# A change to a kernel

A Trainium2 kernel in raw Bass. Each change is traced through the code before it is run; then its result is given, and at the end why.

## The inputs

The reference program's inputs, by name, type and shape:

~~~text
x: float32 [32, 64, 128]
ctx_1024: float32 [32, 64, 128]
fside_BxSx3_0: float32 [32, 64, 3]
L0_attn_gain: float32 []
L0_attn_w_q: float32 [128, 128]
L0_attn_w_k: float32 [128, 128]
L0_attn_w_v: float32 [128, 128]
L0_attn_w_o: float32 [128, 128]
L0_xattn_Wq: float32 [128, 128]
L0_xattn_bq: float32 [128]
L0_xattn_Wk: float32 [128, 128]
L0_xattn_bk: float32 [128]
L0_xattn_Wv: float32 [128, 128]
L0_xattn_bv: float32 [128]
L0_xattn_Wo: float32 [128, 128]
L0_xattn_bo: float32 [128]
L0_ffn_w_gate: int32 [384, 128]
L0_ffn_w_up: int32 [384, 128]
L0_ffn_w_down: int32 [128, 384]
L1_attn_w_q: float32 [128, 128]
L1_attn_s_q: float32 []
L1_attn_b_q: float32 [128]
L1_attn_w_k: float32 [128, 128]
L1_attn_s_k: float32 []
L1_attn_b_k: float32 [128]
L1_attn_w_v: float32 [128, 128]
L1_attn_s_v: float32 []
L1_attn_b_v: float32 [128]
L1_attn_w_o: float32 [128, 128]
L1_attn_s_o: float32 []
L1_attn_b_o: float32 [128]
L1_xattn_Wq: float32 [128, 128]
L1_xattn_bq: float32 [128]
L1_xattn_Wk: float32 [128, 128]
L1_xattn_bk: float32 [128]
L1_xattn_Wv: float32 [128, 128]
L1_xattn_bv: float32 [128]
L1_xattn_Wo: float32 [128, 128]
L1_xattn_bo: float32 [128]
L1_xattn_P: float32 [16, 16]
L1_ffn_w_gate: float32 [384, 128]
L1_ffn_w_up: float32 [384, 128]
L1_ffn_w_down: float32 [128, 384]
L2_attn_w_attn: float32 [128, 384]
L2_attn_w_proj: float32 [128, 128]
L2_xattn_ln_m_g: float32 [128]
L2_xattn_ln_m_b: float32 [128]
L2_xattn_ln_l_g: float32 [128]
L2_xattn_ln_l_b: float32 [128]
L2_xattn_Wq: float32 [128, 1024]
L2_xattn_Wkv: float32 [128, 2048]
L2_xattn_Wout: float32 [1024, 128]
L2_ffn_base_w: float32 [128, 128]
L2_ffn_base_b: float32 [128]
L2_ffn_lora_A: float32 [8, 128, 16]
L2_ffn_lora_B: float32 [8, 16, 128]
L2_ffn_router_w: float32 [8, 128]
L2_ffn_router_b: float32 [8]
L3_attn_Wq: float32 [128, 128]
L3_attn_Wk: float32 [128, 128]
L3_attn_Wv: float32 [128, 128]
L3_attn_conv_q: float32 [128, 4]
L3_attn_conv_k: float32 [128, 4]
L3_attn_conv_v: float32 [128, 4]
L3_attn_Wb: float32 [128, 4]
L3_attn_fir_s: float32 [128, 3]
L3_attn_fir_m: float32 [128, 15]
L3_attn_fir_l: float32 [128, 64]
L3_attn_gW1: float32 [2688, 256]
L3_attn_gb1: float32 [256]
L3_attn_gW2: float32 [256, 20]
L3_attn_gb2: float32 [20]
L3_attn_log_tau: float32 [4]
L3_attn_eps_logit: float32 [4, 5]
L3_attn_norm_w: float32 [32]
L3_attn_Wo: float32 [128, 128]
L3_xattn_Wq: float32 [128, 128]
L3_xattn_bq: float32 [128]
L3_xattn_Wk: float32 [128, 128]
L3_xattn_bk: float32 [128]
L3_xattn_Wv: float32 [128, 128]
L3_xattn_bv: float32 [128]
L3_xattn_Wo: float32 [128, 128]
L3_xattn_bo: float32 [128]
L3_ffn_router_w: float32 [128, 8]
L3_ffn_w1: float32 [8, 128, 128]
L3_ffn_w2: float32 [8, 128, 128]
L3_ffn_shared_gate_up: float32 [128, 256]
L3_ffn_shared_down: float32 [128, 128]
L3_ffn_shared_gate_w: float32 [128, 1]
~~~

## The kernel

This version passes the check below. Parts that the changes do not touch are left out, as marked.

~~~python
from contextlib import ExitStack
import numpy as np
import concourse.bass as bass
from concourse import mybir
ALU = mybir.AluOpType
ACT = mybir.ActivationFunctionType
AX = mybir.AxisListType.X
F32 = mybir.dt.float32
I32 = mybir.dt.int32
P = 128
SEQ = 64
B = 32
NTOK = B * SEQ
NT = NTOK // P
NS = 2
TS = 2
ST = TS * P
SQ = ST // SEQ
NITER = NT // (NS * TS)
H, HD = 16, 8
GR = 4
V9 = HD + 1
H2, D2 = 16, 64
KV2 = 2 * SEQ
HID = 384
NE = 8
RND = 1.5 * 2.0 ** 23
ARENA = 8704
LATENCY = 80.0
PERIODS = np.geomspace(0.01, 1.0, 4).astype(np.float32)
INV_FREQ = (2.0 * np.pi / PERIODS).astype(np.float32)
PI_A, PI_B = 6.28125, 0.0019340515136718750
PI_C = float(2 * np.pi - PI_A - PI_B)
def constants():
    i = np.arange(P)[:, None]
    j = np.arange(P)[None, :]
    c = {}
    c["ident"] = (i == j)
    c["fold"] = (i % SEQ == np.arange(SEQ)[None, :])
    c["causal"] = (i % SEQ <= j % SEQ)
    c["within"] = (i // SEQ == j // SEQ) & (i <= j)
    for m in (1, 2, 4, 8, 16, 32):
        c[f"up{m}"] = (i // (2 * m) == j // (2 * m)) & ((j // m) % 2 == 1) & ((i // m) % 2 == 0)
    c["blocks"] = (i // 32 == j // 32)
    c["ident32"] = (i % 32 == np.arange(32)[None, :])
    c["head_bias"] = np.where(i // HD == j // HD, 0.0, -1e30)
    c["parity"] = ((i // HD) % 2 == np.arange(2)[None, :])
    c["pair"] = ((i // (2 * HD)) % 2 == np.arange(2)[None, :])
    c["headsel"] = (i // 32 == np.arange(4)[None, :])
    d = np.arange(P) % HD
    rows = np.arange(8)[:, None]
    c["sin_sel"] = np.pad(np.where(rows == d % 4, np.where(d < 4, -1.0, 1.0), 0.0), ((0, P - 8), (0, 0)))
    c["cos_sel"] = np.pad((rows - 4 == d % 4) * 1.0, ((0, P - 8), (0, 0)))
    k = np.arange(156)[None, :]
    c["statsel"] = (k - 76 == i // 32)
    e = np.arange(NE)
    c["before"] = np.broadcast_to((e[None, :] < e[:, None]).reshape(1, NE * NE), (P, NE * NE))
    c["half_neg"] = np.full((P, 8), -0.5)
# ... lines 59 to 61 left out
    c["one_row"] = np.ones((P, P))
    return {n: np.ascontiguousarray(a, dtype=np.float32) for n, a in c.items()}
def offsets(widths):
    at, n = {}, 0
    for name, w in widths:
        at[name] = (n, w)
        n += w
    return at, n
CONST_W = [(n, a.shape[1]) for n, a in constants().items()]
A_W = [("L0a_gain", 1)] + [(f"L0x_{n}", w) for n, w in (("Wq", P), ("Wk", P), ("Wv", P), ("Wo", P), ("bq", 1),
       ("bk", 1), ("bv", 1), ("bo", P))] + \
      [(f"L1a_{n}", w) for n, w in (("Wq", P), ("Wk", P), ("Wv", P), ("Wo", P), ("bq", 1), ("bk", 1), ("bv", 1),
       ("bo", P), ("sq", 1), ("sk", 1), ("sv", 1), ("so", 1))] + \
      [(f"L1x_{n}", w) for n, w in (("Wq", P), ("Wk", P), ("Wv", P), ("Wo", P), ("bq", 1), ("bk", 1), ("bv", 1),
       ("bo", P), ("P", H))]
RAW_W = [("L0a_w", 4 * P), ("L1f_w", 9 * P)]
C_W = [("L2a_w", 3 * P), ("L2a_Wo", P), ("L2x_mg", 1), ("L2x_mb", 1), ("L2x_lg", 1), ("L2x_lb", 1),
# ... lines 79 to 82 left out
       ("L3x_Wq", P), ("L3x_Wk", P), ("L3x_Wv", P), ("L3x_Wo", P), ("L3x_bq", 1), ("L3x_bk", 1), ("L3x_bv", 1),
       ("L3x_bo", P), ("L3x_Wqp", P), ("L3x_Wkp", P), ("L3x_bqp", 1), ("L3x_bkp", 1),
       ("L3f_in", NE + 1), ("L3f_w1", NE * P), ("L3f_w2", NE * P), ("L3f_gu", 2 * P), ("L3f_down", P)]
NSTAT = 20 * 256
CONST, NCONST = offsets(CONST_W)
AW, NAW = offsets(A_W)
RAW, NRAW = offsets(RAW_W)
CW, NCW = offsets(C_W)
class Step:
    def __init__(self, queue, lane, after, fn, a, k):
        self.queue, self.lane, self.after, self.fn, self.a, self.k = queue, lane, after, fn, a, k
        self.counted, self.token, self.end, self.rest = False, None, 0.0, 0.0
        self.cost = queue.cost(fn, a)
class Queue:
    def __init__(self, eng, sem, fixed, per_column):
        self.eng, self.sem, self.n, self.known = eng, sem, 0, {}
        self.fixed, self.per_column = fixed, per_column
        self.recorder, self.pending = None, []
    def cost(self, fn, a):
        columns = max(int(np.prod(t.shape[1:])) for t in a if isinstance(t, bass.AP))
        return self.fixed + self.per_column * columns
    def put(self, fn, *a, **k):
        if self.recorder is None:
            return fn(*a, **k)
        step = Step(self, self.recorder.lane, self.pending, fn, a, k)
        self.pending = []
        self.recorder.steps.append(step)
        return step
    def mark(self, ins):
        if isinstance(ins, Step):
            ins.counted = True
            return ins
        self.n += 1
        ins.then_inc(self.sem, 1)
        return self, self.n
    def wait(self, *tokens):
        for t in tokens:
            if t is None:
                continue
            if self.recorder is not None:
                self.pending.append(t)
                continue
            q, n = t
            if self.known.get(q, 0) < n:
                self.eng.wait_ge(q.sem, n)
                self.known[q] = n
    def do(self, after, fn, *a, **k):
        self.wait(*after)
        return self.mark(self.put(fn, *a, **k))
    def matmul(self, *a, **k):
        return self.put(self.eng.matmul, *a, **k)
    def transpose(self, *a, **k):
        return self.put(self.eng.transpose, *a, **k)
    def reset(self):
        self.n, self.known = 0, {}
class Recorder:
    def __init__(self, queues):
        self.queues, self.steps, self.lane = queues, [], None
    def record(self, lane, work, *args):
        outer, self.lane = self.lane, lane
        for q in self.queues:
            q.recorder = self
        work(*args)
        self.lane = outer
        if outer is None:
            for q in self.queues:
                assert not q.pending
                q.recorder = None
    def flush(self):
        lines = {}
        for step in self.steps:
            lines.setdefault((step.lane, step.queue), []).append(step)
        before = {}
        for line in lines.values():
            before.update(zip(line[1:], line))
        for step in reversed(self.steps):
            step.rest += step.cost
            for t in step.after:
                t.rest = max(t.rest, step.rest + LATENCY)
            if step in before:
                before[step].rest = max(before[step].rest, step.rest)
        free = {q: 0.0 for q in self.queues}
        heads = {key: 0 for key in lines}
        while heads:
            best = None
            for (lane, q), n in heads.items():
                step = lines[lane, q][n]
                if any(t.token is None for t in step.after):
                    continue
                start = max([free[q]] + [t.end + LATENCY for t in step.after])
                rank = (start, -step.rest)
                if best is None or rank < best[0]:
                    best = rank, (lane, q), step
            (start, _), (lane, q), step = best
            step.end = free[q] = start + step.cost
            q.recorder = None
            q.wait(*[t.token for t in step.after])
            ins = step.fn(*step.a, **step.k)
            if step.counted:
                step.token = q.mark(ins)
            heads[lane, q] += 1
            if heads[lane, q] == len(lines[lane, q]):
                del heads[lane, q]
        self.steps = []
def bc(ap, axis, n):
    u = ap.unsqueeze(axis)
    shape = list(u.shape)
    shape[axis] = n
    return u.to_broadcast(shape)
def decoder(nc, x, ctx_in, coords, const_d, aw_d, raw_d, intw_d, cw_d, stat_d, out):
    es = ExitStack()
    with es:
        def sb(name, shape, dt=F32):
            return es.enter_context(nc.sbuf_tensor(name, shape, dt))
        X = sb("X", [P, NT, P])
        CT = sb("CT", [P, NTOK])
        CN = sb("CN", [P, NTOK])
        ROT = sb("ROT", [P, 2, NTOK])
        XT = ROT[:, 0, :]
        CC = sb("CC", [P, NCONST])
        WA = sb("WA", [P, NAW])
        WC = sb("WC", [P, NCW])
        L0A = sb("L0A", [P, 4, P])
        L0F = sb("L0F", [P, 9, P])
        L1F = sb("L1F", [P, 9, P])
        G1S = sb("G1S", [P, 256])
        AR = sb("AR", [P, NS, ARENA])
        MASKS = sb("MASKS", [P, 24])
        SM = sb("SM", [P, 64])
        PR5 = sb("PR5", [P, 44])
        PS = [es.enter_context(nc.psum_tensor(f"PS{s}", [P, 4, 512], F32)) for s in range(NS)]
        sems = [es.enter_context(nc.semaphore(f"s_{n}")) for n in ("pe", "act", "dve", "pool")]
        s_load = es.enter_context(nc.semaphore("s_load"))
        s_late = es.enter_context(nc.semaphore("s_late"))
        s_raw = es.enter_context(nc.semaphore("s_raw"))
        s_out = es.enter_context(nc.semaphore("s_out"))
        engines = ((nc.tensor, 0.0, 1.7), (nc.scalar, 200.0, 0.72), (nc.vector, 65.0, 1.05), (nc.gpsimd, 100.0, 2.2))
        pe, act, dve, pool = queues = [Queue(e, s, *price) for (e, *price), s in zip(engines, sems)]
        V, A, G, T = nc.vector, nc.scalar, nc.gpsimd, pe
        def sync_all():
            nc.all_engine_barrier(sems_to_clear=range(sems[0].num, sems[-1].num + 1))
            for q in queues:
                q.reset()
        def drain_all():
            last = [(q, q.n) for q in queues if q.n]
            for q in queues:
                q.wait(*last)
            nc.sync.wait_ge(sems[2], dve.n)
            sync_all()
        recorder = Recorder(queues)
        def cc(name):
            o, w = CONST[name]
            return CC[:, o:o + w]
        def wa(name):
            o, w = AW[name]
            return WA[:, o:o + w]
        def wc(name):
            o, w = CW[name]
            return WC[:, o:o + w]
        ident = cc("ident")
        flat = AR[:, :, :].rearrange("p s n -> p (s n)")
        raw = flat[:, 0:NRAW]
# ... lines 245 to 287 left out
        V.wait_ge(s_load, 32)
        nc.tensor.wait_ge(s_load, 32)
        G.wait_ge(s_load, 32)
        for e in (A, V, nc.tensor, G):
# ... lines 292 to 307 left out
        for k, (src, ready, dst) in enumerate([(ctok, None, CT)] * 4 + [(cnt, b2, CN)] * 4):
# ... lines 309 to 366 left out
        def mask_columns(o, w, name, scaled):
            for k, (bias, scale, mask) in enumerate((("bq", "sq", "parity"), ("bk", "sk", "pair"))):
                for h in range(2):
                    mk = cc(mask)[:, h:h + 1]
                    if scaled:
                        dve.do([], V.tensor_tensor, MASKS[:, o + 4 * k + 2 * h:o + 4 * k + 2 * h + 1], mk,
                               w(f"{name}_{scale}"), ALU.mult)
                    else:
                        dve.do([], V.tensor_copy, MASKS[:, o + 4 * k + 2 * h:o + 4 * k + 2 * h + 1], mk)
                    dve.do([], V.tensor_tensor, MASKS[:, o + 4 * k + 2 * h + 1:o + 4 * k + 2 * h + 2], mk,
                           w(f"{name}_{bias}"), ALU.mult)
# ... lines 378 to 380 left out
        def norm(st, ready):
# ... lines 382 to 395 left out
            st.normed = act.do([m], A.copy, st.xt[:, :], st.ps[:, 0, 0:ST])
        def values(st, src, ready, weight, bank):
            pe.wait(ready)
            w4 = weight.rearrange("p (r g n) -> p r g n", r=GR, g=2)
# ... lines 400 to 409 left out
            return t
        def softmax(st, scored, width, E, AT, scale):
            ps, exps, copies = st.ps, [], []
            for r in range(GR):
                n = 512 // width
                sc3 = ps[:, r, :].rearrange("p (a k) -> p a k", k=width)
                er = E[:, 512 * r:512 * r + 512]
                mx = st.sc[:, 64 + 8 * r:64 + 8 * r + n]
                a = dve.do([scored[r]], V.tensor_reduce, mx, sc3, AX, ALU.max)
                a = dve.do([a], V.tensor_tensor, er.rearrange("p (a k) -> p a k", k=width), sc3, bc(mx, 2, width),
                           ALU.subtract)
                exps.append(act.do([a], A.activation, er, er, ACT.Exp, scale=scale))
            for r in range(GR):
                pe.wait(exps[r])
                for n in range(4):
                    m = T.transpose(ps[:, r, n * P:(n + 1) * P], E[:, (4 * r + n) * P:(4 * r + n + 1) * P], ident)
                m = pe.mark(m)
                on, fn = ((act, A.copy), (dve, V.tensor_copy))[r % 2]
                copies.append(on.do([m], fn, AT[:, 512 * r:512 * r + 512], ps[:, r, :]))
            return copies
        def rsqrt(y, x_, tmp, ready):
            yi, xi = y.bitcast(I32), x_.bitcast(I32)
            a = dve.do([ready], V.tensor_scalar, yi, xi, 1, None, ALU.logical_shift_right)
            a = dve.do([a], V.tensor_scalar, yi, yi, -1, 0x5f3759df, ALU.mult, ALU.add)
            for _ in range(3):
                a = dve.do([a], V.tensor_tensor, tmp, y, x_, ALU.mult)
                a = dve.do([a], V.scalar_tensor_tensor, tmp, tmp, -0.5, y, ALU.mult, ALU.mult)
                a = dve.do([a], V.scalar_tensor_tensor, y, tmp, 1.5, y, ALU.add, ALU.mult)
            return a
        def weigh(st, AT, ready, v_ready, eps):
            pe.wait(v_ready, ready[0], ready[1])
            for r in range(GR):
                pe.wait(ready[r])
                for q in range(SQ):
                    o = ((q % 2) * GR + r) * 4 * V9
                    m = T.matmul(st.ps[:, q // 2, o:o + 4 * V9], lhsT=AT[:, (r * SQ + q) * P:(r * SQ + q + 1) * P],
                                 rhs=st.v2[:, q * GR + r, :], start=True, stop=True)
            m = pe.mark(m)
            rec = st.sc[:, 256:320].rearrange("p (b n c) -> p b n c", b=2, c=4)
            for b in range(2):
                o5 = st.ps[:, b, 0:8 * 4 * V9].rearrange("p (n c k) -> p n c k", c=4, k=V9)
                if eps:
                    a = dve.do([m], V.tensor_scalar, rec[:, b, :, :], o5[:, :, :, HD], eps, None, ALU.add)
                    a = dve.do([a], V.reciprocal, rec[:, b, :, :], rec[:, b, :, :])
                else:
                    a = dve.do([m], V.reciprocal, rec[:, b, :, :], o5[:, :, :, HD])
            for b in range(2):
                for h in range(2):
                    rows = slice(64 * h, 64 * h + 64)
                    o5 = st.ps[rows, b, 0:8 * 4 * V9].rearrange("p (n h g k) -> p n h g k", h=2, g=2, k=V9)
                    dst = st.on[rows, :, :].rearrange("p q (r g h d) -> p (q r) g h d", r=GR, g=2, h=2)
                    r4 = rec[rows, b, :, :].rearrange("p n (h g) -> p n h g", h=2)[:, :, h, :]
                    a = dve.do([a], V.tensor_tensor, dst[:, 8 * b:8 * b + 8, :, h, :], o5[:, :, h, :, 0:HD],
                               bc(r4, 3, HD), ALU.mult)
            st.weighed = a
# ... lines 465 to 483 left out
        def attention(st, name, w, src, masks=None, mix=None, rope=None, scale_v=1.0, scale_o=1.0):
# ... lines 485 to 495 left out
            E, AT = ar[:, 4096:6144], ar[:, 6144:8192]
            if mix is None:
                qm = ar[:, 0:2 * ST].rearrange("p (q h t) -> p q h t", q=SQ, h=2)
                km = ar[:, 2 * ST:4 * ST].rearrange("p (q h t) -> p q h t", q=SQ, h=2)
                if rope:
                    cs, r = rope
                    rq = ar[:, 4 * ST:8 * ST].rearrange("p (c n t) -> p c n t", c=2, n=2)
                    for c, biases in enumerate((("bq", "bk"), ("bqp", "bkp"))):
                        for k, bias in enumerate(biases):
                            a = dve.do([m, r], V.scalar_tensor_tensor, rq[:, c, k, :], ps[:, 2 * k, c * ST:(c + 1) * ST],
                                       w(f"{name}_{bias}"), cs[:, c, :], ALU.add, ALU.mult)
                    a = dve.do([a], V.tensor_tensor, rq[:, 0, :, :], rq[:, 0, :, :], rq[:, 1, :, :], ALU.add)
                    evs = []
                    for k, dst in enumerate((qm, km)):
                        for h in range(2):
                            mk = cc(("parity", "pair")[k])[:, h:h + 1]
                            src3 = rq[:, 0, k, :].rearrange("p (q t) -> p q t", q=SQ)
                            if h == 0:
                                evs.append(dve.do([a], V.tensor_scalar, dst[:, :, h, :], src3, mk, None, ALU.mult))
                            else:
                                evs.append(act.do([a], A.activation, dst[:, :, h, :], src3, ACT.Copy, scale=mk))
                else:
                    evs = []
                    for k, dst in enumerate((qm, km)):
                        for h in range(2):
                            o = masks + 4 * k + 2 * h
                            src3 = ps[:, 2 * k, 0:ST].rearrange("p (q t) -> p q t", q=SQ)
                            if k == 0:
                                evs.append(dve.do([m], V.tensor_scalar, dst[:, :, h, :], src3, MASKS[:, o:o + 1],
                                                  MASKS[:, o + 1:o + 2], ALU.mult, ALU.add))
                            else:
                                evs.append(act.do([m], A.activation, dst[:, :, h, :], src3, ACT.Identity,
                                                  scale=MASKS[:, o:o + 1], bias=MASKS[:, o + 1:o + 2]))
                pe.wait(v_ready, *evs)
                scored = []
                for r0 in (0, 2):
                    for q in range(SQ):
                        for r in (r0, r0 + 1):
                            rows = slice(32 * r, 32 * r + 32)
                            m = T.matmul(ps[:, r, q * P:(q + 1) * P], lhsT=qm[rows, q, :, :], rhs=km[rows, q, :, :],
                                         start=True, stop=True)
                    scored += [pe.mark(m)] * 2
            else:
                qf, kf = AT[:, 0:ST], AT[:, ST:2 * ST]
                a = dve.do([m], V.tensor_scalar, qf, ps[:, 0, 0:ST], w(f"{name}_bq"), None, ALU.add)
                b = act.do([m], A.activation, kf, ps[:, 2, 0:ST], ACT.Identity, bias=w(f"{name}_bk"))
                qp = ar[:, 0:16 * ST].rearrange("p (q g t) -> p q g t", q=SQ, g=H)
                q3 = qf.rearrange("p (q t) -> p q t", q=SQ)
                ts = []
                for g in range(H):
                    if g % 8 < 5:
                        ts.append(dve.do([a], V.tensor_scalar, qp[:, :, g, :], q3, mix[:, g:g + 1], None, ALU.mult))
                    else:
                        ts.append(act.do([a], A.activation, qp[:, :, g, :], q3, ACT.Copy, scale=mix[:, g:g + 1]))
                pe.wait(v_ready, b)
                scored = []
                for r in range(GR):
                    pe.wait(*ts[4 * r:4 * r + 4])
                    for q in range(SQ):
                        for g in (2 * r, 2 * r + 1):
                            o = q * P + (g % 2) * SEQ
                            m = T.matmul(ps[:, r, o:o + SEQ], lhsT=qp[:, q, 2 * g:2 * g + 2, :],
                                         rhs=kf[:, q * SEQ:(q + 1) * SEQ], start=True, stop=True)
                    scored.append(pe.mark(m))
            copies = softmax(st, scored, SEQ, E, AT, float(1 / np.sqrt(np.float32(HD))))
            weigh(st, AT, copies, v_ready, None)
            project_out(st, w(f"{name}_Wo"), scale_v, w(f"{name}_bv"), scale_o, (st.xb[:, :, :], xb))
        def l0_attention(st):
            norm(st, st.done)
            ps, ar = st.ps, st.ar
            pe.wait(st.normed)
            w = L0A[:, :, :].rearrange("p w d -> p (w d)")
            for j in range(TS):
                T.matmul(ps[:, j, 0:2 * P], lhsT=st.xt[:, j * P:(j + 1) * P], rhs=w[:, 0:2 * P], start=True, stop=True)
            m = T.matmul(ps[:, 2, 0:ST], lhsT=w[:, 2 * P:3 * P], rhs=st.xt[:, :], start=True, stop=True)
# ... lines 571 to 575 left out
            a = act.do([m], A.square, sq, pq)
            vt_ready = act.do([m], A.copy, vt, ps[:, 2, 0:ST])
            ss = st.sc[:, 64:128].rearrange("p (j n) -> p j n", j=TS)
            a = dve.do([a], V.tensor_reduce, ss, sq, AX, ALU.add)
# ... lines 580 to 586 left out
            for q in range(SQ):
                rows = slice(SEQ * (q % 2), SEQ * (q % 2) + SEQ)
                m = T.matmul(ps[:, q % 2, (q // 2) * P:(q // 2 + 1) * P], lhsT=qf[rows, q // 2, 0:P],
                             rhs=qf[rows, q // 2, P:2 * P], start=True, stop=True)
# ... lines 591 to 593 left out
            a = dve.do([m], V.tensor_tensor, g4, ps[:, 0:2, 0:2 * P].rearrange("p a (b n) -> p a b n", b=2),
                       bc(bc(cc("head_bias"), 1, 2), 1, 2), ALU.add)
            a = dve.do([a], V.tensor_reduce, mx, g4, AX, ALU.max)
            a = dve.do([a], V.tensor_tensor, g4, g4, bc(mx, 3, P), ALU.subtract)
            a = act.do([a], A.activation, g4, g4, ACT.Exp, scale=0.125)
            a = dve.do([a], V.tensor_reduce, mx, g4, AX, ALU.add)
            a = dve.do([a], V.reciprocal, mx, mx)
# ... lines 601 to 606 left out
            mm = ar[:, 2048:2560]
            a = act.do([m], A.copy, mm, ps[:, 3, :])
            pe.wait(a, vt_ready)
            for q in range(SQ):
# ... lines 611 to 640 left out
        def l2_attention(st):
# ... lines 642 to 666 left out
            AT = ar[:, 6144:8192]
# ... lines 668 to 680 left out
        def l2_cross(st):
# ... lines 682 to 693 left out
            E = ar[:, 6400:8448]
            AT = ar[:, 2048:4096]
# ... lines 696 to 708 left out
            for half in range(TS):
                q0 = 2 * half
                kvt = st.kvt[:, q0:q0 + 2, :]
                pe.wait(kv_ready, free)
                for c in range(8):
                    m = T.matmul(ps[:, c // 4, (c % 4) * P:(c % 4 + 1) * P], lhsT=wc("L2x_Wq")[:, c * P:(c + 1) * P],
# ... lines 715 to 737 left out
                for n, (b0, after) in enumerate(((2, prev[1][0]), (0, v_ready))):
                    pe.wait(after)
                    for c in range(4):
                        m = T.matmul(ps[:, b0 + c // 2, (c % 2) * 256:(c % 2) * 256 + 256],
# ... lines 742 to 745 left out
                    keys.append(on.do([m], fn, kf[:, 1024 * n:1024 * n + 1024], p2[:, 512 * b0:512 * b0 + 1024]))
                pe.wait(*keys)
                scored = []
                for q in range(2):
# ... lines 750 to 765 left out
                O, OT = E[:, 0:1024], E[:, 1024:2048]
# ... lines 767 to 787 left out
        def ranks(st, lg, ready, ties, gt, cnt):
            le = bc(lg, 3, NE)
            lj = bc(lg, 2, NE)
            a = dve.do([ready], V.tensor_tensor, gt, lj, le, ALU.is_gt)
            if ties is not None:
                b = dve.do([ready], V.tensor_tensor, ties, lj, le, ALU.is_equal)
                b = dve.do([b], V.tensor_tensor, ties, ties,
                           bc(cc("before").rearrange("p (e j) -> p e j", e=NE), 1, TS), ALU.mult)
                a = dve.do([a, b], V.tensor_tensor, gt, gt, ties, ALU.add)
            return dve.do([a], V.tensor_reduce, cnt, gt, AX, ALU.add)
        def l2_ffn(st):
# ... lines 799 to 802 left out
            N = P + NE
# ... lines 804 to 911 left out
        def l3_attention(st):
# ... lines 913 to 940 left out
            for k in range(3):
                o4 = acc[:, k * ST:(k + 1) * ST].rearrange("p (q t) -> p q t", q=SQ)
                a = None
                for tap in range(4):
                    src = cb[:, 4 * k:4 * k + 4, tap:tap + SEQ]
                    wt = wc("L3a_conv")[:, 4 * k + tap:4 * k + tap + 1]
                    if tap == 0:
                        a = dve.do([c], V.tensor_scalar, o4, src, wt, None, ALU.mult)
                    else:
                        a = dve.do([a], V.scalar_tensor_tensor, o4, src, wt, o4, ALU.mult, ALU.add)
            a = act.do([a], A.activation, th, acc, ACT.Tanh, scale=0.5)
            a = dve.do([a], V.scalar_tensor_tensor, s3, th, 1.0, acc, ALU.add, ALU.mult)
            a = dve.do([a], V.tensor_scalar, s3, s3, 0.5, None, ALU.mult)
            q_t, k_t, v_t = (s3[:, k * ST:(k + 1) * ST] for k in range(3))
            v4 = v_t.rearrange("p (q t) -> p q t", q=SQ)
            f = pool.do([a, z2], G.tensor_copy, vp[:, :, 63:127], v4)
            sq = acc[:, 0:512]
            s = act.do([a], A.square, sq, s3[:, 0:512])
            pe.wait(s)
            for k in range(2):
                for j in range(TS):
                    m = T.matmul(ps[:, 2, 16 + (k * TS + j) * 4:16 + (k * TS + j) * 4 + 4],
                                 lhsT=sq[:, k * ST + j * P:k * ST + (j + 1) * P], rhs=cc("headsel"), start=True, stop=True)
            m = pe.mark(m)
            ss = sc[:, 16:32].rearrange("p (k h j) -> p k h j", k=2, j=TS)
# ... lines 966 to 975 left out
            def taps():
                f_ = [f] * 3
                for tap in range(64):
                    for n, (K, o) in enumerate(((3, 0), (15, 3), (64, 18))):
                        if tap >= K:
                            continue
                        f4 = fir[:, n * ST:(n + 1) * ST].rearrange("p (q t) -> p q t", q=SQ)
                        src = vp[:, :, 64 - K + tap:128 - K + tap]
                        wt = wc("L3a_fir")[:, o + tap:o + tap + 1]
                        if tap == 0:
                            f_[n] = dve.do([f_[n]], V.tensor_scalar, f4, src, wt, None, ALU.mult)
                        else:
                            f_[n] = dve.do([f_[n]], V.scalar_tensor_tensor, f4, src, wt, f4, ALU.mult, ALU.add)
                taps_done.extend(f_)
            recorder.record(("taps", st.s), taps)
            pe.wait(a)
            for j in range(TS):
                m = T.transpose(ps[:, 3, j * P:(j + 1) * P], v_t[:, j * P:(j + 1) * P], ident)
            m = pe.mark(m)
            for j in range(TS):
                p1 = act.do([m], A.copy, paths[:, j, 4, :], ps[:, 3, j * P:(j + 1) * P])
            for j in range(TS):
                p2 = dve.do([m, b2, p1], V.tensor_tensor, bv[:, j, :].rearrange("p (h d) -> p h d", h=4),
                            ps[:, 3, j * P:(j + 1) * P].rearrange("p (h d) -> p h d", h=4), bc(br[:, :, j], 2, 32), ALU.mult)
            gm = ar[:, D0:D0 + 1024].rearrange("p (h j n) -> p h j n", h=4, j=TS)
            gu = ar[:, D0 + 1024:D0 + 2048].rearrange("p (n k) -> p n k", k=P)
            tb = ar[:, D0 + 2048:D0 + 3072].rearrange("p (n k) -> p n k", k=P)
            pb = ar[:, D0 + 3072:D0 + 4096].rearrange("p (n k) -> p n k", k=P)
            tc, ttc, pc = (ar[:, D0 + 4096 + 256 * n:D0 + 4352 + 256 * n].rearrange("p (n k) -> p n k", k=32)
                           for n in range(3))
            yv, zv = ttc, pc
            wv = ar[:, D0 + 4864:D0 + 5120].rearrange("p (n k) -> p n k", k=32)
            pe.wait(p1, p2)
            for j in range(TS):
                for h in range(4):
                    rows = slice(32 * h, 32 * h + 32)
                    m = T.matmul(ps[:, h, j * P:(j + 1) * P], lhsT=k_t[rows, j * P:(j + 1) * P],
                                 rhs=k_t[rows, j * P:(j + 1) * P], start=True, stop=True)
            m = pe.mark(m)
            g_ready = act.do([m, a], A.copy, gm, ps[:, :, 0:ST].rearrange("p h (j n) -> p h j n", j=TS))
            g8 = gm.rearrange("p h j n -> p (h j) n")
            i32 = bc(cc("ident32"), 1, 8)
            t_ready = dve.do([a], V.tensor_copy, tc, i32)
            tt_ready = dve.do([], V.tensor_copy, ttc, i32)
            tb_ready = dve.do([], V.tensor_copy, tb, bc(ident, 1, 8))
            dd8 = bc(sc[:, 48:56], 2, 32)
            blocks = bc(cc("blocks").rearrange("p (b k) -> p b k", b=4), 1, 8)
            prev = None
            for m_ in (1, 2, 4, 8, 16):
                u = pool.do([g_ready, prev], G.tensor_tensor, gu, g8, bc(cc(f"up{m_}"), 1, 8), ALU.mult)
                pe.wait(u, t_ready)
                for n in range(8):
                    m = T.matmul(ps[:, 0, n * 32:(n + 1) * 32], lhsT=gu[:, n, :], rhs=tc[:, n, :], start=True, stop=True)
                prev = m = pe.mark(m)
                a = dve.do([m], V.tensor_tensor, pc, ps[:, 0, 0:256].rearrange("p (n k) -> p n k", k=32), dd8, ALU.mult)
                e = dve.do([a], V.tensor_tensor, pb.rearrange("p n (b k) -> p n b k", b=4), bc(pc, 2, 4), blocks, ALU.mult)
                pe.wait(a, tb_ready)
                for n in range(8):
                    m = T.matmul(ps[:, 1, n * 32:(n + 1) * 32], lhsT=tb[:, n, :], rhs=pc[:, n, :], start=True, stop=True)
                mx_ = pe.mark(m)
                pe.wait(e, tt_ready)
                for n in range(8):
                    m = T.matmul(ps[:, 2, n * 32:(n + 1) * 32], lhsT=pb[:, n, :], rhs=ttc[:, n, :], start=True, stop=True)
                m = pe.mark(m)
                t_ready = dve.do([mx_], V.tensor_tensor, tc, tc, ps[:, 1, 0:256].rearrange("p (n k) -> p n k", k=32),
                                 ALU.subtract)
                tt_ready = dve.do([m], V.tensor_tensor, ttc, ttc, ps[:, 2, 0:256].rearrange("p (n k) -> p n k", k=32),
                                  ALU.subtract)
                tb_ready = dve.do([tt_ready], V.tensor_tensor, tb.rearrange("p n (b k) -> p n b k", b=4), bc(ttc, 2, 4),
                                  blocks, ALU.mult)
            u = pool.do([prev], G.tensor_tensor, gu, g8, bc(cc("up32"), 1, 8), ALU.mult)
            pe.wait(tb_ready, t_ready)
            for h in range(4):
                for j in range(TS):
                    n = h * TS + j
                    m = T.matmul(ps[:, 0, n * 32:(n + 1) * 32], lhsT=tb[:, n, :], rhs=bv[:, j, 32 * h:32 * h + 32],
                                 start=True, stop=True)
            m = pe.mark(m)
            a = dve.do([m], V.tensor_copy, yv, ps[:, 0, 0:256].rearrange("p (n k) -> p n k", k=32))
            pe.wait(a, u)
            for n in range(8):
                m = T.matmul(ps[:, 1, n * 32:(n + 1) * 32], lhsT=gu[:, n, :], rhs=yv[:, n, :], start=True, stop=True)
            m = pe.mark(m)
            a = dve.do([m], V.tensor_tensor, zv, ps[:, 1, 0:256].rearrange("p (n k) -> p n k", k=32), dd8, ALU.mult)
            pe.wait(a)
            for n in range(8):
                m = T.matmul(ps[:, 2, n * 32:(n + 1) * 32], lhsT=tb[:, n, :], rhs=zv[:, n, :], start=True, stop=True)
            m = pe.mark(m)
            a = dve.do([m], V.tensor_tensor, wv, yv, ps[:, 2, 0:256].rearrange("p (n k) -> p n k", k=32), ALU.subtract)
            pe.wait(a)
            for j in range(TS):
                for h in range(4):
                    rows = slice(32 * h, 32 * h + 32)
                    m = T.matmul(ps[:, h, j * P:(j + 1) * P], lhsT=k_t[rows, j * P:(j + 1) * P],
                                 rhs=q_t[rows, j * P:(j + 1) * P], start=True, stop=True)
            m = pe.mark(m)
            lt = pb
            a = dve.do([m], V.tensor_tensor, lt.rearrange("p (h j) n -> p h j n", h=4),
                       ps[:, :, 0:ST].rearrange("p h (j n) -> p h j n", j=TS), bc(bc(cc("within"), 1, TS), 1, 4), ALU.mult)
            pe.wait(a)
            for n in range(8):
                m = T.matmul(ps[:, 0, n * 32:(n + 1) * 32], lhsT=lt[:, n, :], rhs=wv[:, n, :], start=True, stop=True)
            m = pe.mark(m)
            for j in range(TS):
                a = dve.do([m], V.tensor_tensor, paths[:, j, 3, :].rearrange("p (h d) -> p h d", h=4),
                           ps[:, 0, 0:256].rearrange("p (h j d) -> p h j d", h=4, j=TS)[:, :, j, :],
                           bc(rr[:, 0, :, j], 2, 32), ALU.mult)
            pe.wait(a, *taps_done)
            for j in range(TS):
                for n in range(3):
                    m = T.transpose(ps[:, j, n * P:(n + 1) * P], fir[:, n * ST + j * P:n * ST + (j + 1) * P], ident)
            m = pe.mark(m)
            for j in range(TS):
                p1 = act.do([m], A.copy, paths[:, j, 0:3, :], ps[:, j, 0:3 * P].rearrange("p (c n) -> p c n", c=3))
            pr = ar[:, D0:D0 + 1280]
            p4 = ar[:, 1536:2816].rearrange("p (n d) -> p n d", d=32)
            stt = sc[:, 320:480].rearrange("p (n s) -> p n s", s=4)
# ... lines 1093 to 1096 left out
            e = dve.do([s_], V.tensor_reduce, raw3[:, 1, :], pr.rearrange("p (n d) -> p n d", d=32), AX, ALU.add)
            for k, src in enumerate((b, e, c)):
                a = dve.do([src], V.tensor_scalar, stt[:, :, k], raw3[:, k, :], 1.0 / 32, None, ALU.mult)
            c = rsqrt(sc[:, 112:152], raw3[:, 1, :], sc[:, 152:192], e)
            c = dve.do([c], V.tensor_tensor, stt[:, :, 3], raw3[:, 1, :], sc[:, 112:152], ALU.mult)
            pe.wait(c, a)
            for j in range(TS):
                m = T.transpose(ps[0:80, 0, j * P:(j + 1) * P], sc[:, 320 + 80 * j:400 + 80 * j], ident)
            m = pe.mark(m)
            sT = ar[0:80, D0 + 1280:D0 + 1280 + ST]
            a = act.do([m], A.copy, sT, ps[0:80, 0, 0:ST])
            pe.wait(a)
            for c in range(2):
# ... lines 1110 to 1113 left out
            m = pe.mark(m)
            hg = ar[:, D0 + 1536:D0 + 2048]
            for c in range(2):
                a = act.do([m], A.activation, hg[:, c * ST:(c + 1) * ST], ps[:, 1, c * ST:(c + 1) * ST], ACT.Gelu,
# ... lines 1118 to 1190 left out
        U = flat[:, 0:6144].rearrange("p (k n) -> p k n", k=3)
        Gt = flat[:, 6144:12288].rearrange("p (k n) -> p k n", k=3)
        XQ = [flat[:, 12288 + 512 * n:12800 + 512 * n] for n in range(2)]
        TH = [flat[:, 13312 + 1536 * n:14848 + 1536 * n].rearrange("p (k n) -> p k n", k=3) for n in range(2)]
        NC = 4
        CH = NTOK // NC
        AM = sb("AM", [P, 16])
        SCB = sb("SCB", [P, 16])
        row = sb("row", [1, P])
        top = sb("top", [1, 1])
        bank = [PS[n // 4][:, n % 4, :] for n in range(8)]
# ... lines 1202 to 1215 left out
        def chunk(t, c):
            return t[:, :, c * CH:(c + 1) * CH]
# ... lines 1218 to 1315 left out
        dve.do([a], V.tensor_scalar, PR5[:, 24:28], PR5[:, 28:32], -1.0, 1.0, ALU.mult, ALU.add)
        nc.tensor.wait_ge(s_late, 32)
        for n in range(20):
            m = T.matmul(PS[1][0:80, 0, 0:256], lhsT=cc("statsel")[:, 76 - 4 * n:156 - 4 * n],
# ... lines 1320 to 1343 left out
def kernel(**inputs):
# ... lines 1345 to 1348 left out
    def rows(vec):
        return np.broadcast_to(np.reshape(vec, (1, -1)), (P, np.size(vec)))
    def col(vec):
        return np.reshape(vec, (P, 1))
    def chunks(a):
        return a.reshape(-1, P, a.shape[1]).transpose(1, 0, 2).reshape(P, -1)
    def pack(table, widths):
        parts = [table[n] for n, _ in widths]
        for p_, (n, w) in zip(parts, widths):
            assert p_.shape == (P, w), (n, p_.shape, w)
        return np.ascontiguousarray(np.concatenate(parts, axis=1))
    aw = {"L0a_gain": rows(t["L0_attn_gain"])}
    for n, src in (("L0x", "L0_xattn"), ("L1x", "L1_xattn"), ("L3x", "L3_xattn")):
# ... lines 1362 to 1407 left out
    aps = [nc.dram_tensor(n, a.shape, mybir.dt.from_np(a.dtype), kind="ExternalInput").ap() for n, a in arrays.items()]
    out = nc.dram_tensor("out_0", (NTOK, P), F32, kind="ExternalOutput").ap()
# ... lines 1410 to 1413 left out
~~~

## The check

Each version is built for the chip and then run in the instruction-level simulator with its race detector on. The run must end, and the outputs must be finite and agree with the reference within bounds. A version can fail by a data race, a semaphore race, a deadlock, NaN or inf, wrong values, a read of memory that it has not written, or a refusal by the build. The simulator fills memory that was never written with NaN and refuses most reads of bytes that still belong to an earlier tile. The race detector takes semaphore waits and drains, with what follows from them, as order. Queue order serves between TensorE's matmuls and transposes, except in the row-tile case below; on another engine it does not order a compute instruction's write after an earlier compute instruction's read, whatever the distance. It also counts as data races, when nothing orders them, two engines on one PSUM bank and 32-partition quadrant, reads included; two matmuls from different row tiles of one tiling mode into one bank and quadrant; and two Pool instructions in which different Q7 cores both read or both write the same 16 partitions, the cores being counted from each operand's start partition. A wait on an engine's compute instruction covers its earlier compute instructions. Most reads of SBUF or PSUM bytes last written under another tensor's name are refused, padding included.

## Change 1, to the kernel above

~~~diff
--- before.py
+++ after.py
@@ -26,7 +26,6 @@
 NE = 8
 RND = 1.5 * 2.0 ** 23
 ARENA = 8704
-LATENCY = 80.0
 PERIODS = np.geomspace(0.01, 1.0, 4).astype(np.float32)
 INV_FREQ = (2.0 * np.pi / PERIODS).astype(np.float32)
 PI_A, PI_B = 6.28125, 0.0019340515136718750
@@ -38,10 +37,11 @@
     c["ident"] = (i == j)
     c["fold"] = (i % SEQ == np.arange(SEQ)[None, :])
     c["causal"] = (i % SEQ <= j % SEQ)
-    c["within"] = (i // SEQ == j // SEQ) & (i <= j)
-    for m in (1, 2, 4, 8, 16, 32):
-        c[f"up{m}"] = (i // (2 * m) == j // (2 * m)) & ((j // m) % 2 == 1) & ((i // m) % 2 == 0)
-    c["blocks"] = (i // 32 == j // 32)
+    c["within"] = (i % SEQ <= np.arange(SEQ)[None, :])
+    i32, j32 = i % 32, np.arange(32)[None, :]
+    for m in (1, 2, 4, 8, 16):
+        c[f"up{m}"] = (i32 // (2 * m) == j32 // (2 * m)) & ((j32 // m) % 2 == 1) & ((i32 // m) % 2 == 0)
+    c["first_half"] = ((i // 32) % 2 == 0)
     c["ident32"] = (i % 32 == np.arange(32)[None, :])
     c["head_bias"] = np.where(i // HD == j // HD, 0.0, -1e30)
     c["parity"] = ((i // HD) % 2 == np.arange(2)[None, :])
@@ -92,13 +92,16 @@
     def __init__(self, queue, lane, after, fn, a, k):
         self.queue, self.lane, self.after, self.fn, self.a, self.k = queue, lane, after, fn, a, k
         self.counted, self.token, self.end, self.rest = False, None, 0.0, 0.0
-        self.cost = queue.cost(fn, a)
+        self.cost = queue.cost(fn, a, k)
 class Queue:
-    def __init__(self, eng, sem, fixed, per_column):
+    def __init__(self, eng, sem, fixed, per_column, latency):
         self.eng, self.sem, self.n, self.known = eng, sem, 0, {}
-        self.fixed, self.per_column = fixed, per_column
+        self.fixed, self.per_column, self.latency = fixed, per_column, latency
         self.recorder, self.pending = None, []
-    def cost(self, fn, a):
+    def cost(self, fn, a, k):
+        if "lhsT" in k:
+            n, m = (int(np.prod(t.shape[1:])) for t in (a[0], k["lhsT"]))
+            return self.per_column * (2 * m if n < 0.72 * m else max(m, n))
         columns = max(int(np.prod(t.shape[1:])) for t in a if isinstance(t, bass.AP))
         return self.fixed + self.per_column * columns
     def put(self, fn, *a, **k):
@@ -149,6 +152,8 @@
                 assert not q.pending
                 q.recorder = None
     def flush(self):
+        def lane_rank(lane):
+            return (0, lane) if isinstance(lane, int) else (1, lane[1])
         lines = {}
         for step in self.steps:
             lines.setdefault((step.lane, step.queue), []).append(step)
@@ -158,7 +163,7 @@
         for step in reversed(self.steps):
             step.rest += step.cost
             for t in step.after:
-                t.rest = max(t.rest, step.rest + LATENCY)
+                t.rest = max(t.rest, step.rest + t.queue.latency)
             if step in before:
                 before[step].rest = max(before[step].rest, step.rest)
         free = {q: 0.0 for q in self.queues}
@@ -169,8 +174,8 @@
                 step = lines[lane, q][n]
                 if any(t.token is None for t in step.after):
                     continue
-                start = max([free[q]] + [t.end + LATENCY for t in step.after])
-                rank = (start, -step.rest)
+                start = max([free[q]] + [t.end + t.queue.latency for t in step.after])
+                rank = (start, lane_rank(lane))
                 if best is None or rank < best[0]:
                     best = rank, (lane, q), step
             (start, _), (lane, q), step = best
@@ -216,7 +221,8 @@
         s_late = es.enter_context(nc.semaphore("s_late"))
         s_raw = es.enter_context(nc.semaphore("s_raw"))
         s_out = es.enter_context(nc.semaphore("s_out"))
-        engines = ((nc.tensor, 0.0, 1.7), (nc.scalar, 200.0, 0.72), (nc.vector, 65.0, 1.05), (nc.gpsimd, 100.0, 2.2))
+        engines = ((nc.tensor, 0.0, 1.67, 330.0), (nc.scalar, 200.0, 0.72, 60.0), (nc.vector, 65.0, 1.05, 150.0),
+                   (nc.gpsimd, 150.0, 2.2, 200.0))
         pe, act, dve, pool = queues = [Queue(e, s, *price) for (e, *price), s in zip(engines, sems)]
         V, A, G, T = nc.vector, nc.scalar, nc.gpsimd, pe
         def sync_all():
@@ -554,8 +560,9 @@
                     for q in range(SQ):
                         for g in (2 * r, 2 * r + 1):
                             o = q * P + (g % 2) * SEQ
-                            m = T.matmul(ps[:, r, o:o + SEQ], lhsT=qp[:, q, 2 * g:2 * g + 2, :],
-                                         rhs=kf[:, q * SEQ:(q + 1) * SEQ], start=True, stop=True)
+                            for h in range(2):
+                                m = T.matmul(ps[64 * h:64 * h + 64, r, o:o + SEQ], lhsT=qp[:, q, 2 * g + h, :],
+                                             rhs=kf[:, q * SEQ:(q + 1) * SEQ], start=True, stop=True)
                     scored.append(pe.mark(m))
             copies = softmax(st, scored, SEQ, E, AT, float(1 / np.sqrt(np.float32(HD))))
             weigh(st, AT, copies, v_ready, None)
@@ -997,84 +1004,78 @@
             for j in range(TS):
                 p2 = dve.do([m, b2, p1], V.tensor_tensor, bv[:, j, :].rearrange("p (h d) -> p h d", h=4),
                             ps[:, 3, j * P:(j + 1) * P].rearrange("p (h d) -> p h d", h=4), bc(br[:, :, j], 2, 32), ALU.mult)
-            gm = ar[:, D0:D0 + 1024].rearrange("p (h j n) -> p h j n", h=4, j=TS)
-            gu = ar[:, D0 + 1024:D0 + 2048].rearrange("p (n k) -> p n k", k=P)
-            tb = ar[:, D0 + 2048:D0 + 3072].rearrange("p (n k) -> p n k", k=P)
-            pb = ar[:, D0 + 3072:D0 + 4096].rearrange("p (n k) -> p n k", k=P)
-            tc, ttc, pc = (ar[:, D0 + 4096 + 256 * n:D0 + 4352 + 256 * n].rearrange("p (n k) -> p n k", k=32)
-                           for n in range(3))
-            yv, zv = ttc, pc
-            wv = ar[:, D0 + 4864:D0 + 5120].rearrange("p (n k) -> p n k", k=32)
+            def blocks(k, base):
+                return ar[:, D0 + base + 256 * k:D0 + base + 256 * k + 256].rearrange("p (n k) -> p n k", k=32)
+            gc, g32 = blocks(0, 1280), blocks(1, 1280)
+            tc, ttc, pc, wv = (blocks(k, 4096) for k in range(4))
+            yv, zv = pc, tc
+            quarters = [slice(32 * b, 32 * b + 32) for b in range(4)]
+            def products(bank, lhs, rhs, pair=0):
+                for n in range(8):
+                    for b, rows in enumerate(quarters):
+                        src = quarters[b ^ pair]
+                        m = T.matmul(ps[rows, bank, n * 32:(n + 1) * 32], lhsT=lhs[src, n, :], rhs=rhs(src, n),
+                                     start=True, stop=True)
+                return pe.mark(m)
             pe.wait(p1, p2)
             for j in range(TS):
-                for h in range(4):
-                    rows = slice(32 * h, 32 * h + 32)
-                    m = T.matmul(ps[:, h, j * P:(j + 1) * P], lhsT=k_t[rows, j * P:(j + 1) * P],
-                                 rhs=k_t[rows, j * P:(j + 1) * P], start=True, stop=True)
-            m = pe.mark(m)
-            g_ready = act.do([m, a], A.copy, gm, ps[:, :, 0:ST].rearrange("p h (j n) -> p h j n", j=TS))
-            g8 = gm.rearrange("p h j n -> p (h j) n")
+                for h, feats in enumerate(quarters):
+                    for b, rows in enumerate(quarters):
+                        t0, t1 = j * P + 32 * b, j * P + 32 * (b ^ 1 if b % 2 == 0 else b)
+                        for o, t in ((0, t0), (256, t1)):
+                            n = h * TS + j
+                            m = T.matmul(ps[rows, 0, o + n * 32:o + n * 32 + 32], lhsT=k_t[feats, t0:t0 + 32],
+                                         rhs=k_t[feats, t:t + 32], start=True, stop=True)
+            m = pe.mark(m)
+            p0 = ps[:, 0, :].rearrange("p (c n k) -> p c n k", c=2, k=32)
+            g_ready = act.do([m, a], A.copy, gc, p0[:, 0, :, :])
+            g32_ready = act.do([m], A.activation, g32, p0[:, 1, :, :], ACT.Copy, scale=cc("first_half"))
+            ups = []
+            for k in range(5):
+                ups.append(pool.do([g_ready], G.tensor_tensor, blocks(k, 0), gc, bc(cc(f"up{2 ** k}"), 1, 8), ALU.mult))
             i32 = bc(cc("ident32"), 1, 8)
             t_ready = dve.do([a], V.tensor_copy, tc, i32)
             tt_ready = dve.do([], V.tensor_copy, ttc, i32)
-            tb_ready = dve.do([], V.tensor_copy, tb, bc(ident, 1, 8))
             dd8 = bc(sc[:, 48:56], 2, 32)
-            blocks = bc(cc("blocks").rearrange("p (b k) -> p b k", b=4), 1, 8)
-            prev = None
-            for m_ in (1, 2, 4, 8, 16):
-                u = pool.do([g_ready, prev], G.tensor_tensor, gu, g8, bc(cc(f"up{m_}"), 1, 8), ALU.mult)
-                pe.wait(u, t_ready)
-                for n in range(8):
-                    m = T.matmul(ps[:, 0, n * 32:(n + 1) * 32], lhsT=gu[:, n, :], rhs=tc[:, n, :], start=True, stop=True)
-                prev = m = pe.mark(m)
-                a = dve.do([m], V.tensor_tensor, pc, ps[:, 0, 0:256].rearrange("p (n k) -> p n k", k=32), dd8, ALU.mult)
-                e = dve.do([a], V.tensor_tensor, pb.rearrange("p n (b k) -> p n b k", b=4), bc(pc, 2, 4), blocks, ALU.mult)
-                pe.wait(a, tb_ready)
-                for n in range(8):
-                    m = T.matmul(ps[:, 1, n * 32:(n + 1) * 32], lhsT=tb[:, n, :], rhs=pc[:, n, :], start=True, stop=True)
-                mx_ = pe.mark(m)
-                pe.wait(e, tt_ready)
-                for n in range(8):
-                    m = T.matmul(ps[:, 2, n * 32:(n + 1) * 32], lhsT=pb[:, n, :], rhs=ttc[:, n, :], start=True, stop=True)
-                m = pe.mark(m)
-                t_ready = dve.do([mx_], V.tensor_tensor, tc, tc, ps[:, 1, 0:256].rearrange("p (n k) -> p n k", k=32),
-                                 ALU.subtract)
-                tt_ready = dve.do([m], V.tensor_tensor, ttc, ttc, ps[:, 2, 0:256].rearrange("p (n k) -> p n k", k=32),
-                                  ALU.subtract)
-                tb_ready = dve.do([tt_ready], V.tensor_tensor, tb.rearrange("p n (b k) -> p n b k", b=4), bc(ttc, 2, 4),
-                                  blocks, ALU.mult)
-            u = pool.do([prev], G.tensor_tensor, gu, g8, bc(cc("up32"), 1, 8), ALU.mult)
-            pe.wait(tb_ready, t_ready)
-            for h in range(4):
-                for j in range(TS):
-                    n = h * TS + j
-                    m = T.matmul(ps[:, 0, n * 32:(n + 1) * 32], lhsT=tb[:, n, :], rhs=bv[:, j, 32 * h:32 * h + 32],
-                                 start=True, stop=True)
-            m = pe.mark(m)
-            a = dve.do([m], V.tensor_copy, yv, ps[:, 0, 0:256].rearrange("p (n k) -> p n k", k=32))
-            pe.wait(a, u)
+            bank = [ps[:, k, 0:256].rearrange("p (n k) -> p n k", k=32) for k in range(3)]
+            pe.wait(g32_ready)
+            for k in range(5):
+                pe.wait(ups[k], t_ready)
+                m = products(0, blocks(k, 0), lambda src, n: tc[src, n, :])
+                a = dve.do([m], V.tensor_tensor, pc, bank[0], dd8, ALU.mult)
+                pe.wait(a, tt_ready)
+                if k < 4:
+                    mx_ = products(1, ttc, lambda src, n: pc[src, n, :])
+                m = products(2, pc, lambda src, n: ttc[src, n, :])
+                if k < 4:
+                    t_ready = dve.do([mx_], V.tensor_tensor, tc, tc, bank[1], ALU.subtract)
+                tt_ready = dve.do([m], V.tensor_tensor, ttc, ttc, bank[2], ALU.subtract)
+            pe.wait(tt_ready)
+            m = products(0, ttc, lambda src, n: bv[src, n % TS, 32 * (n // TS):32 * (n // TS) + 32])
+            a = dve.do([m], V.tensor_copy, yv, bank[0])
+            pe.wait(a)
+            m = products(1, g32, lambda src, n: yv[src, n, :], pair=1)
+            a = dve.do([m], V.tensor_tensor, zv, bank[1], dd8, ALU.mult)
+            pe.wait(a)
+            m = products(2, ttc, lambda src, n: zv[src, n, :])
+            a = dve.do([m], V.tensor_tensor, wv, yv, bank[2], ALU.subtract)
+            w_ready = a
+            lt = ar[:, D0 + 2048:D0 + 2560].rearrange("p (n k) -> p n k", k=SEQ)
+            for j in range(TS):
+                for h, feats in enumerate(quarters):
+                    for g in range(2):
+                        n, t = h * TS + j, j * P + 64 * g
+                        m = T.matmul(ps[64 * g:64 * g + 64, 3, n * SEQ:(n + 1) * SEQ], lhsT=k_t[feats, t:t + SEQ],
+                                     rhs=q_t[feats, t:t + SEQ], start=True, stop=True)
+            m = pe.mark(m)
+            a = dve.do([m], V.tensor_tensor, lt, ps[:, 3, :].rearrange("p (n k) -> p n k", k=SEQ),
+                       bc(cc("within"), 1, 8), ALU.mult)
+            pe.wait(a, w_ready)
             for n in range(8):
-                m = T.matmul(ps[:, 1, n * 32:(n + 1) * 32], lhsT=gu[:, n, :], rhs=yv[:, n, :], start=True, stop=True)
-            m = pe.mark(m)
-            a = dve.do([m], V.tensor_tensor, zv, ps[:, 1, 0:256].rearrange("p (n k) -> p n k", k=32), dd8, ALU.mult)
-            pe.wait(a)
-            for n in range(8):
-                m = T.matmul(ps[:, 2, n * 32:(n + 1) * 32], lhsT=tb[:, n, :], rhs=zv[:, n, :], start=True, stop=True)
-            m = pe.mark(m)
-            a = dve.do([m], V.tensor_tensor, wv, yv, ps[:, 2, 0:256].rearrange("p (n k) -> p n k", k=32), ALU.subtract)
-            pe.wait(a)
-            for j in range(TS):
-                for h in range(4):
-                    rows = slice(32 * h, 32 * h + 32)
-                    m = T.matmul(ps[:, h, j * P:(j + 1) * P], lhsT=k_t[rows, j * P:(j + 1) * P],
-                                 rhs=q_t[rows, j * P:(j + 1) * P], start=True, stop=True)
-            m = pe.mark(m)
-            lt = pb
-            a = dve.do([m], V.tensor_tensor, lt.rearrange("p (h j) n -> p h j n", h=4),
-                       ps[:, :, 0:ST].rearrange("p h (j n) -> p h j n", j=TS), bc(bc(cc("within"), 1, TS), 1, 4), ALU.mult)
-            pe.wait(a)
-            for n in range(8):
-                m = T.matmul(ps[:, 0, n * 32:(n + 1) * 32], lhsT=lt[:, n, :], rhs=wv[:, n, :], start=True, stop=True)
+                for b, rows in enumerate(quarters):
+                    keys = slice(64 * (b // 2), 32 * b + 32)
+                    m = T.matmul(ps[rows, 0, n * 32:(n + 1) * 32], lhsT=lt[keys, n, 32 * (b % 2):32 * (b % 2) + 32],
+                                 rhs=wv[keys, n, :], start=True, stop=True)
             m = pe.mark(m)
             for j in range(TS):
                 a = dve.do([m], V.tensor_tensor, paths[:, j, 3, :].rearrange("p (h d) -> p h d", h=4),
~~~

### Trace

1. The hunks, in order.
 - `LATENCY` goes; `Queue` gains a `latency` argument, and `cost` takes `k`.
 - Constants: `within` becomes [P, 64], `up1..up16` [P, 32], `first_half` [P, 1]; `up32` and `blocks` go.
 - `flush` uses a per-queue latency and ranks ties with `lane_rank`.
 - The `engines` tuples grow to four entries.
 - `attention`, mix branch: one 128-column score matmul becomes two of 64 columns, at output partitions 0 and 64 of bank `r`.
 - `l3_attention`: the delta-rule solve is rewritten on 32x32 blocks. It touches PSUM banks 0 to 3 of `st.ps`, and arena columns D0..D0+1792, D0+2048..D0+2560 and D0+4096..D0+5120.

2. Do the cost and queue changes build? `Queue(e, s, *price)` now passes three prices, and `__init__` takes `fixed, per_column, latency`. `Step` calls `queue.cost(fn, a, k)`. For a matmul, `a[0]` is the output AP and `k["lhsT"]` is an AP, so both products form. A transpose has no `lhsT` and takes the old path. `t.queue.latency` exists for a `Step`. This closes.

3. Ranking: `lane_rank` gives `(0, lane)` for an integer and `(1, lane[1])` for `("taps", st.s)`, and the two compare. The top-level recorded lanes lie in left-out lines. A head is issued only when every token in `step.after` is set, and order within each (lane, queue) line is kept. A new interleaving therefore still carries every recorded wait.

4. Constants: `i` is [P, 1], so `first_half` has width 1 and serves as a [P, 1] scale. `i32` is [P, 1] and `j32` is [1, 32], so each `up` is [P, 32]. `CONST_W` takes its widths from the arrays. The printed uses of `up32` and `cc("blocks")` are all removed. Any use in left-out lines cannot be judged.

5. Mix scores: `lhsT=qp[:, q, 2 * g + h, :]` is [128, 64], with output `ps[64 * h:64 * h + 64, r, o:o + SEQ]`. The old matmul stacked heads 2g and 2g+1 on partitions 0..63 and 64..127, which is the same placement. Both halves use all 128 contraction rows, so they differ in column tile and not in row tile, and they write disjoint quadrants. The Trainium skill's PSUM page quotes the vendor as letting different column tiles use one bank in disjoint partitions. This closes.

6. Arena in `l3_attention`: `ups` sit at D0+256k, k = 0..4, ending at D0+1280. `gc` is D0+1280..1536 and `g32` D0+1536..1792. `lt` is D0+2048..2560, and `tc, ttc, pc, wv` end at D0+5120. The old block reached the same end, so the range fits. Each buffer is written by ACT, Pool or DVE before its first matmul: `pe.wait(g32_ready)`, `pe.wait(ups[k], t_ready)`, `pe.wait(a, tt_ready)`.

7. First PSUM use: `pe.wait(p1, p2)` closes the earlier bank 3 reads. Then the loop runs by hand with `lhsT=k_t[feats, t0:t0 + 32]`, output `ps[rows, 0, o + n * 32:...]`.
 - j=0, h=0, b=0: `feats` = partitions 0..31, t0=0, t1=32, n=0; outputs are partitions 0..31 of bank 0, columns 0..31 and 256..287. Row tile 0, column tile 0.
 - j=0, h=0, b=1..3: row tile 0, quadrants 1..3, bank 0.
 - j=0, h=1, b=0: `feats` = 32..63, n=2; output is partitions 0..31 of bank 0, columns 64..95 and 320..351. Row tile 32, quadrant 0.
 - j=0, h=3, b=2: `feats` = 96..127, n=6; quadrant 2 of bank 0, row tile 96.
 - j=1, h=3, b=3, last: n=7, t0=t1=224, columns 224..255 and 480..511 of quadrant 3, bank 0, row tile 96.

8. Can two row tiles therefore be in flight on one bank and quadrant? The (h=0, b=0) and (h=1, b=0) matmuls both have K=32 and M=32, the same tiling mode, at row tiles 0 and 32. Both write bank 0, quadrant 0. Between them stand six other matmuls (b=1..3 with two outputs each) and no wait; the only mark is the `pe.mark(m)` after the whole nest. Disjoint columns do not help: the Trainium skill's PSUM page puts it on software to keep different row tiles off one bank at once, and reports a collision error or wrong sums when they meet. Queue order is no order across row tiles of one tiling mode in one bank and quadrant under the check.

9. Did the removed code share this? It wrote `ps[:, h, j * P:(j + 1) * P]` from `rows = slice(32 * h, 32 * h + 32)`, so row tile h had bank h to itself. The printed scores in `attention` likewise pair row tile r with bank `r`. The new loop folds four row tiles into bank 0, and that separation is lost. The suspicion holds: a data race, independent of how lanes are ranked.

10. `products` with `pair=0`: `rows` and `src` are the same quarter, so quadrant b gets only row tile b. Against the preceding loop's bank 0 writes, `pe.wait(g32_ready)` follows ACT instructions that waited on that loop's mark, so this part is ordered. With `pair=1`, quadrant b gets row tile b^1 alone. Earlier bank 1 writes came from row tile b; they were marked in `mx_`, read by DVE for `t_ready`, and PE waited on `t_ready` at k=4. This closes.

11. Reuse of names: `yv = pc` is written after DVE waits on `m` of `products(0, ttc, ...)`, whose mark covers the k=4 readers of `pc`. `zv = tc` is written after `products(1, g32, ...)`, later than the last reader of `tc`. Both close. `ups` on Pool all start at partition 0 with 128 partitions, so each core keeps its own 16.

12. The score block for `lt`: `ps[64 * g:64 * g + 64, 3, n * SEQ:...]` with `lhsT=k_t[feats, t:t + SEQ]`. At j=0, g=0, h=0 writes partitions 0..63 of bank 3 from row tile 0, and h=1 writes the same partitions from row tile 32. No wait stands between. The fault repeats, four row tiles in bank 3.

13. Final products: keys for b=0 are 0..31, for b=1 0..63, for b=2 64..95, for b=3 64..127. Each quadrant of bank 0 has one row position throughout, and `pe.wait(a, w_ready)` supplies the operands. Nothing further here.

14. Weighing: no printed operand or shape points to a build refusal. The Gram loop of step 7 meets the fault first on every schedule, since unordered row tiles write bank 0 of each quadrant; step 12 repeats it in bank 3. The forecast is that the race detector reports a PSUM conflict between TensorE writes in `l3_attention`.

Verdict before the run: it fails with a data race (chance of passing: 4 in 100).

### Result

The version failed with a data race.

~~~text
PsumBankConflict: PSUM bank conflict (core 0): PE WRITE(PS0) and the earlier PE WRITE(PS0) both use PSUM bank 0, partitions 0-31, and nothing orders them: the earlier instruction is PE instruction #2888 and engine PE is only synchronized with PE instructions through #2878. PSUM collision: two Tensor Engine matmuls from different row tiles (stationary operands at SBUF partitions 0 and 32, tiling mode 32x32) write the same PSUM bank quadrant (partitions 0-31 and 0-31) without ordering. The PE array runs different row tiles of one tiling mode concurrently; on trn2 this is NRT error 1004 (PSUM_COLLISION) at 4 or more fp32 columns per matmul and silently wrong sums at 1-2 columns.
Prior Instruction I-3483 :  PE Matmult out=[dt.float32@PS0_set+256:[[2048, 32], [1, 32]]] in=[dt.float32@AR_set+288:[[17408, 32], [1, 32]], dt.float32@AR_set+256:[[17408, 32], [1, 32]]] start_tensor_calc=True stop_tensor_calc=True tile_size=(32, 32) tile_position=(0, 0) 
Current Instruction I-3491 :  PE Matmult out=[dt.float32@PS0_set+64:[[2048, 32], [1, 32]]] in=[dt.float32@AR_set+557312:[[17408, 32], [1, 32]], dt.float32@AR_set+557312:[[17408, 32], [1, 32]]] start_tensor_calc=True stop_tensor_calc=True tile_size=(32, 32) tile_position=(32, 0) 
~~~

## Trying a fix

Steps 7 and 8 found this: prior I-3483, tile_position (0, 0), and current I-3491, (32, 0), meet in PS0 bank 0, partitions 0-31. Step 12 found the same slip in bank 3. Each head needs its own bank, and the later block must also wait for `w_ready`.

~~~diff
--- before.py
+++ after.py
@@ -1023,12 +1023,12 @@
                     for b, rows in enumerate(quarters):
                         t0, t1 = j * P + 32 * b, j * P + 32 * (b ^ 1 if b % 2 == 0 else b)
-                        for o, t in ((0, t0), (256, t1)):
-                            n = h * TS + j
-                            m = T.matmul(ps[rows, 0, o + n * 32:o + n * 32 + 32], lhsT=k_t[feats, t0:t0 + 32],
+                        for o, t in ((32 * j, t0), (64 + 32 * j, t1)):
+                            m = T.matmul(ps[rows, h, o:o + 32], lhsT=k_t[feats, t0:t0 + 32],
                                          rhs=k_t[feats, t:t + 32], start=True, stop=True)
             m = pe.mark(m)
-            p0 = ps[:, 0, :].rearrange("p (c n k) -> p c n k", c=2, k=32)
-            g_ready = act.do([m, a], A.copy, gc, p0[:, 0, :, :])
-            g32_ready = act.do([m], A.activation, g32, p0[:, 1, :, :], ACT.Copy, scale=cc("first_half"))
+            gp, gp32 = (ps[:, :, o:o + 64].rearrange("p h (j k) -> p h j k", j=TS) for o in (0, 64))
+            g_ready = act.do([m, a], A.copy, gc.rearrange("p (h j) k -> p h j k", h=4), gp)
+            g32_ready = act.do([m], A.activation, g32.rearrange("p (h j) k -> p h j k", h=4), gp32, ACT.Copy,
+                               scale=cc("first_half"))
             ups = []
             for k in range(5):
@@ -1061,14 +1061,16 @@
             a = dve.do([m], V.tensor_tensor, wv, yv, bank[2], ALU.subtract)
             w_ready = a
+            pe.wait(w_ready)
             lt = ar[:, D0 + 2048:D0 + 2560].rearrange("p (n k) -> p n k", k=SEQ)
             for j in range(TS):
                 for h, feats in enumerate(quarters):
                     for g in range(2):
-                        n, t = h * TS + j, j * P + 64 * g
-                        m = T.matmul(ps[64 * g:64 * g + 64, 3, n * SEQ:(n + 1) * SEQ], lhsT=k_t[feats, t:t + SEQ],
+                        t = j * P + 64 * g
+                        m = T.matmul(ps[64 * g:64 * g + 64, h, j * SEQ:(j + 1) * SEQ], lhsT=k_t[feats, t:t + SEQ],
                                      rhs=q_t[feats, t:t + SEQ], start=True, stop=True)
             m = pe.mark(m)
-            a = dve.do([m], V.tensor_tensor, lt, ps[:, 3, :].rearrange("p (n k) -> p n k", k=SEQ),
-                       bc(cc("within"), 1, 8), ALU.mult)
+            a = dve.do([m], V.tensor_tensor, lt.rearrange("p (h j) n -> p h j n", h=4),
+                       ps[:, :, 0:TS * SEQ].rearrange("p h (j n) -> p h j n", j=TS),
+                       bc(bc(cc("within"), 1, TS), 1, 4), ALU.mult)
             pe.wait(a, w_ready)
             for n in range(8):
~~~

Head h alone now writes bank h in both blocks, so no quadrant receives two row tiles without order. `pe.wait(p1, p2)` already guarded all four banks in the passing kernel; `pe.wait(w_ready)` covers the DVE reads of banks 0 to 2 and the earlier `products`. The evacuations keep the order h, j, with 128 columns used per bank. The new risk is a rearranged view; the larger one is a later fault in the new solve that the first stop hid. Chance of passing: 85 in 100.

The patched version passed the check.

The run confirms that the patched version passes; it was not run on a chip. The patch cures the fault: bank `h` takes row tile `h` alone in both loops. The bank 3 mend was not tested alone. `pe.wait(w_ready)` gives up overlap of the `lt` products with the last `wv` subtraction. "Each head needs its own bank" is too strong: one bank with a wait between heads would also order them.

## Why change 1 failed

The message and the Trainium skill's PSUM page give one rule: different row tiles of one tiling mode need ordering on one bank and quadrant, even for disjoint columns. The removed code gave row tile `h` its own bank `h`, so its queue needed no wait there. The fault is one that a chip would meet: the message gives error 1004 at 4 or more fp32 columns, and these have 32 (not run on a chip).

The trace in hindsight. Step 8 decided it, and step 9 correctly found what had protected the removed code.

The second fault, step 12's four row tiles in bank 3, was not reached by the first run. The patched version does not have it: those products go to `ps[64 * g:64 * g + 64, h, j * SEQ:(j + 1) * SEQ]`, after `pe.wait(w_ready)`.

The build-refusal doubt is settled, since both versions reached the simulator. Steps 3 and 4 leaned partly on left-out lines, and both said so; neither carried the verdict.

To carry over. When matmuls are cut into row tiles and their outputs packed into fewer PSUM banks, list the row tile, bank and quadrant of each output: two row tiles of one tiling mode in one bank and quadrant must be ordered, by a wait for instance, whatever their columns.
